# A change to a kernel

A Trainium2 kernel in raw Bass. Each change is traced through the code before it is run; then its result is given, and at the end why.

## The inputs

From the reference program:

~~~python
kernel_name = 'mk_perceiver_d1_seqx_r4_5a2f39'
~~~

The reference program's inputs, by name, type and shape:

~~~text
x: float32 [2, 256, 512]
ctx_2048: float32 [2, 4096, 512]
itok_BxS_0_1023: int32 [2, 256]
L0_xattn_W_kvc: float32 [512, 128]
L0_xattn_W_dq: float32 [512, 192]
L0_xattn_W_uq: float32 [192, 2048]
L0_xattn_W_qr: float32 [192, 1024]
L0_xattn_W_uk: float32 [128, 2048]
L0_xattn_W_kr: float32 [128, 64]
L0_xattn_W_uv: float32 [128, 2048]
L0_xattn_W_o: float32 [2048, 512]
L0_attn_Wq: float32 [512, 1024]
L0_attn_Wk: float32 [512, 512]
L0_attn_Wv: float32 [512, 512]
L0_attn_Wo: float32 [1024, 512]
L0_ffn_w_gate: float32 [1408, 512]
L0_ffn_w_up: float32 [1408, 512]
L0_ffn_w_down: float32 [512, 1408]
L0_ffn_up_reorder_index: int32 [512]
L0_ffn_down_reorder_index: int32 [1408]
~~~

## The kernel

This version passes the check below. Parts that the changes do not touch are left out, as marked.

~~~python
from contextlib import ExitStack
import numpy as np
import concourse.bass as bass
from concourse import mybir
F32 = mybir.dt.float32
BF16 = mybir.dt.bfloat16
I32 = mybir.dt.int32
U32 = mybir.dt.uint32
ALU = mybir.AluOpType
ACT = mybir.ActivationFunctionType
AX = mybir.AxisListType
P = 128
B, S, D = 2, 256, 512
LK = 4096
NT = B * S // P
TPB = S // P
DC = D // P
H, HD, KVC, QC, R = 16, 128, 128, 192, 64
# ... lines 19 to 21 left out
GQ = P // H
NG = P // GQ
GK = WIN * GQ
EIGHT = GK - GQ
XSCALE = 1.0 / float(np.sqrt(np.float32(HD + R)))
NEG = -1e30
NH, NKV, AD = 16, 8, 64
REP = NH // NKV
# ... lines 30 to 40 left out
ROUND = 1.5 * 2.0 ** 14
FP8_MAX = 448.0
EPS = 1e-5
HG = 4
WARM = 2
NP = H // 2
NHG = H // HG
# ... lines 48 to 54 stand in the diff
class Banks:
    def __init__(self, tensors, done, read):
        self.tensors, self.done, self.read = tensors, done, read
        self.n, self.n_done, self.n_read = 0, [0] * len(tensors), [0] * len(tensors)
        self.slots = {}
    def take(self, key):
        assert key not in self.slots, key
        i = self.n % len(self.tensors)
        self.n += 1
        free = (self.read[i], self.n_read[i])
        self.n_done[i] += 1
        self.n_read[i] += 1
        s = Slot(self.tensors[i], free, (self.done[i], self.n_done[i]), (self.read[i], self.n_read[i]))
        self.slots[key] = s
        return s
# ... lines 70 to 77 left out
def units(i):
    return 4 if i % TPB else 2
def unit_no(i, u):
    return i // TPB * 6 + i % TPB * 2 + u
def qsteps(ti, place):
    first = sum(map(sum, QSTEPS[:ti])) + sum(QSTEPS[ti][:place])
    return range(first, first + QSTEPS[ti][place])
def qtops(ti, place):
    return [(j + 2) // 3 for j in qsteps(ti, place) if (j == 0 or j % 3 == 1) and (j + 2) // 3 < NPC]
def turned(ti, point):
    def out(t, place):
        return [j // 3 - 1 for j in qsteps(t, place) if j and j % 3 == 0]
    if point == 0:
        return out(ti - 1, 9)[1:] + out(ti - 1, 10)[1:] if ti else []
    if point == 5:
        return (out(ti, 9) + out(ti, 10))[:1]
    return [p for place in {1: (0, 1), 2: (2, 3), 3: (4, 5), 4: (6, 7, 8)}[point] for p in out(ti, place)]
# ... lines 95 to 102 left out
        self.nc, self.at = nc, at
# ... lines 104 to 108 left out
def build(nc, a, out):
    with ExitStack() as es:
        T, A, V, G, SP = nc.tensor, nc.scalar, nc.vector, nc.gpsimd, nc.sync
        def sem(name):
            return es.enter_context(nc.semaphore(name))
        banks = Banks([es.enter_context(nc.psum_tensor(f"ps{i}", [P, 512], F32)) for i in range(7)],
                      [sem(f"s_ps_done{i}") for i in range(7)], [sem(f"s_ps_read{i}") for i in range(7)])
        obank = Banks([es.enter_context(nc.psum_tensor("psO", [P, 512], F32))], [sem("s_po_done")], [sem("s_po_read")])
        at, ot_at = banks.slots, obank.slots
# ... lines 118 to 122 left out
        useg_i, beg, base = m.put("useg_i", [NT * GQ, NG], I32), m.put("beg", [P, NT]), m.put("base", [P, 3 * NT + 7])
        segi, bstart, qrow = base[:, 0:NT].bitcast(I32), base[:, NT:2 * NT], base[:, 2 * NT:3 * NT]
        first, own4 = base[:, 3 * NT:3 * NT + 3], base[:, 3 * NT + 3:]
# ... lines 126 to 129 left out
        tri = m.put("tri", [P, P])
# ... lines 131 to 142 left out
        m.at = at_vo = at_fold + 4 * DC * NH * AD
        vo = m.put("vo", [P, H * D])
# ... lines 145 to 147 left out
        pat, mtmp = m.put("pat", [NT * GQ, 2 * GK]), m.put("mtmp", [NT * GQ, 4 * GK])
        useg = m.put("useg", [NT * GQ, NG])
        wm.append(m.put("wm2", [P, FI], BF16))
        m.at = at_small + SMALL
# ... lines 152 to 158 left out
        oc = m.put("oc", [P, P * H])
# ... lines 160 to 165 left out
        pt9, kn9, prob9 = m.put("pt9", [P, 4 * P]), m.put("kn9", [P, KVC]), m.put("prob9", [P, NG * GQ])
        assert m.at <= at_kr + 4 * HG * D
        m.at = at_kr + 4 * HG * D
        at_qa = m.at
        qa, qr, kc8 = m.put("qa", [P, P * H]), m.put("qr", [P, P * H // 2]), m.put("kc8", [P, NG * EIGHT])
        assert m.at <= at_qa + 8 * HG * D
        m.at = at_qa + 8 * HG * D
        wqr_lo, tabT = m.put("wqr_lo", [P, H * R]), m.put("tabT", [P, NT * P])
# ... lines 174 to 176 left out
        vw = [Arena(nc, o).put(f"vw{g}", [HD, HG * VOW]) for g, o in enumerate((at_wr0, at_wr2, at_tiles, at_pr))]
# ... lines 178 to 197 left out
        px = [m.put(f"px{i}", [P, 8 * P]) for i in range(3)]
# ... lines 199 to 208 left out
        rden = [m.put(f"rden{i}", [P, 2 * REP]) for i in range(2)]
# ... lines 210 to 213 left out
        ld = {n: sem("s_ld_" + n) for n in (
            "ident", "base", "pat", "useg", "wdq", "x1", "x2", "tab", "wkvc", "wkr", "wqr", "wq", "wk", "wv", "wao", "tri", "cg", "kt9", "qtab", "di",
# ... lines 216 to 226 left out
        s_wkj, s_exp, s_rec, s_prob = (sem(n) for n in ("s_wkj", "s_exp", "s_rec", "s_prob"))
# ... lines 228 to 231 left out
        s_px, s_tri = sem("s_px"), sem("s_tri")
# ... lines 233 to 237 left out
        def take(key, ring=banks):
            ps = ring.take(key)
            if ps.free[1]:
                T.wait_ge(*ps.free)
            return ps
        def pd_at(i):
            return (at if i == NT - 1 else ot_at)["pd", i]
# ... lines 245 to 248 left out
        def by_hq(buf, h0, n, step=1):
            return buf.rearrange("p (g h q) -> p h g q", h=H, q=GQ)[:, h0:h0 + (n - 1) * step + 1:step]
# ... lines 251 to 260 left out
        def rotary_queries(ti, n):
            for c in range(2):
                src = at["qr", ti, n].t[c * R:(c + 1) * R, :].rearrange("p (h g q) -> p h g q", h=4, q=GQ)
                for e in range(2):
                    dst = qr[e * R:(e + 1) * R, :].rearrange("p (g h q) -> p h g q", h=H, q=GQ)
                    yield dst[:, 2 * n + c::4], src[:, :, e * NG // 2:(e + 1) * NG // 2]
        def own_heads(n):
            g = first_group(n)
# ... lines 269 to 276 stand in the diff
                    ins = T.matmul(o, l, rh, start=n == 0, stop=n == len(terms) - 1)
            return ins
        def pe_query_fold(j):
            w = qk[:, j * QKW:(j + 1) * QKW]
            ps = take(("g", j))
            T.wait_ge(ld_qk[j], 16)
            for i in range(2):
# ... lines 284 to 288 left out
        def pe_output_fold(g):
            T.wait_ge(ld_vw[g], 16)
            for i in range(HG):
                w = vw[g][:, i * VOW:(i + 1) * VOW]
                ps = take(("vo", g * HG + i))
                T.matmul(ps.t[:], w[:, 0:KVC], w[:, KVC:], start=True, stop=True).then_inc(ps.done[0], 1)
        def pe_h_transpose(key, made, no):
            ps = take(key)
            T.wait_ge(made, no + 1)
            for k in range(DC):
                ins = T.transpose(ps.t[:, k * P:(k + 1) * P], hN[:, k * P:(k + 1) * P], ident[:])
            ins.then_inc(ps.done[0], 1)
        def pe_window_transposes(ti, s, *places):
            if ti == 0:
# ... lines 303 to 309 stand in the diff
                    ins = T.transpose(ps.t[:, k * P:(k + 1) * P], cg[:, o:o + P], ident[:])
                ins.then_inc(ps.done[0], 1)
        def pe_key_latents(ti, s):
            ps = take(("kl", ti, s))
            for jj in range(3):
                T.wait_ge(*at["wt", ti, 3 * s + jj].read)
            cb = ct[(3 * ti + s) % 2]
            matmuls([(ps.t[:, 0:3 * P], [(wkvc[:, k * KVC:(k + 1) * KVC], cb[:, k * 3 * P:(k + 1) * 3 * P])
                                         for k in range(DC)])]).then_inc(ps.done[0], 1)
        def pe_output_projection(ti, turn):
            po = take(("xo", ti), obank)
            if ti == 0:
                for h in (H - 2, H - 1, 2 * HG - 2, 2 * HG - 1):
                    T.wait_ge(*at["vo", h].read)
            for n in range(4):
                T.wait_ge(*at["oc", ti, n].read)
            for h in range(H):
                if turn and h == H // 2:
                    pe_turn(turned(ti + 1, 4))
                    pe_weights_transposed(ti + 1, 0)
                ins = T.matmul(po.t[:], oc[:, h * P:(h + 1) * P], vo[:, h * D:(h + 1) * D], start=h == 0, stop=h == H - 1)
            ins.then_inc(po.done[0], 1)
        def pe_turn(pieces):
            for p in pieces:
                T.wait_ge(s_wout, p + 1)
                T.wait_ge(s_identb, 1)
                for n, (o, blocks) in enumerate(halves(p)):
                    ps = take(("wq", p, n))
                    pb = ps.t[:].bitcast(BF16)
                    for j in range(blocks):
                        ins = T.transpose(pb[:, j * P:(j + 1) * P], wm[p % 3][:, (o + j) * P:(o + j + 1) * P], identb[:])
                    ins.then_inc(ps.done[0], 1)
        def pe_queries(ti, key, bank, lo, hi, first):
            ps = [take((key, ti, bank + n)) for n in range(2)]
# ... lines 344 to 352 left out
        def pe_cross(ti):
            pe_window_transposes(ti, 0)
            for s in range(3):
                if s < 2:
                    pe_window_transposes(ti, s + 1)
# ... lines 358 to 362 left out
                if s == 0:
                    pe_turn(turned(ti, 0))
            if ti == 0:
# ... lines 366 to 368 left out
                ps = take("tabT")
# ... lines 370 to 372 left out
            pq = take(("qc", ti))
# ... lines 374 to 378 left out
            pe_turn(turned(ti, 1))
            if ti == 0:
                T.wait_ge(s_wkj, 1)
            for s in range(3):
                ps = take(("kr", ti, s))
                T.wait_ge(*at["kl", ti, s].read)
                kv = kc[:, 0:NG * GK].rearrange("p (g j q) -> p j g q", g=NG, j=WIN)
                matmuls([(ps.t[:, jj * P:(jj + 1) * P], [(wkj[:, (3 * s + jj) * P:(3 * s + jj + 1) * P], kv[:, 3 * s + jj])])
                         for jj in range(3)]).then_inc(ps.done[0], 1)
# ... lines 388 to 397 left out
            pe_turn(turned(ti, 2))
            T.wait_ge(s_kc8, ti + 1)
            for n in range(2):
                ps = take(("kn", ti, n))
# ... lines 402 to 405 left out
            ps = take(("kn", ti, 2))
# ... lines 407 to 416 left out
            for half_ in range(2):
                pair = [take(("sc", ti, 2 * half_ + e)) for e in range(2)]
                for e in range(2):
                    first = first_group(2 * half_ + e)
                    T.matmul(pair[e].t[:, 0:4 * GK], eg[:, ti * P:(ti + 1) * P], msk[:, first * GK:(first + 4) * GK], start=True, stop=False)
                for e in range(2):
                    for i in range(4):
                        g = first_group(2 * half_ + e) + i
                        for m in range(2):
                            c = slice(m * 64, (m + 1) * 64)
                            T.matmul(pair[e].t[c, i * GK:(i + 1) * GK], qa[:, g * P:(g + 1) * P][:, c], kc[:, g * GK:g * GK + GK],
                                     start=False, stop=False, tile_position=(0, m * 64))
                for i in range(4):
                    g = 4 * half_ + i
                    for e in range(2):
                        rows = slice(e * R, (e + 1) * R)
                        for m in range(2):
                            c = slice(m * 64, (m + 1) * 64)
                            ins = T.matmul(pair[e].t[c, i * GK:(i + 1) * GK], qr[rows, g * P:(g + 1) * P][:, c], kr[rows, g * GK:g * GK + GK],
                                           start=False, stop=i == 3, tile_position=(e * R, m * 64))
                        if i == 3:
                            ins.then_inc(pair[e].done[0], 1)
            if ti == 0:
                pe_output_fold(1)
            pe_turn(turned(ti, 3))
            if ti == NT - 1:
                pe_h_transpose(("shT", 0), s_hN_s, 0)
            if ti:
                pe_output_projection(ti - 1, True)
            else:
                pe_turn(turned(0, 4))
            for n in range(2):
# ... lines 449 to 471 stand in the diff
        def pe_weights_transposed(ti, half_):
            ps = take(("pT", ti, half_))
            T.wait_ge(s_prob, 4 * ti + 2 * half_ + 2)
            for i in range(4):
# ... lines 476 to 484 stand in the diff
            T.wait_ge(*at["pT", ti, half_].read)
            for i in range(4):
                for e in range(2):
                    b, rows = 4 * half_ + i, slice(e * EIGHT, (e + 1) * EIGHT)
                    T.matmul(ps[e].t[:, i * P:(i + 1) * P], kn[rows, b * P:(b + 1) * P], pt[half_][rows, i * P:(i + 1) * P],
                             start=i == 0, stop=False, tile_position=(e * EIGHT, 0))
        def pe_project_queries(i, n):
            ps = take(("sq", i, n))
# ... lines 493 to 496 left out
        def pe_project_keys(i):
            ps = take(("sk", i))
# ... lines 499 to 502 left out
        def pe_project_values(i):
            ps = take(("sv", i))
# ... lines 505 to 507 left out
        def pe_project_transposes(i):
            for n in range(2):
                ps = take(("skT", i, n))
# ... lines 511 to 514 left out
            for n in range(2):
                ps = take(("sqT", i, n))
# ... lines 517 to 520 left out
        def unit_blocks(i, u):
            if i % TPB:
                return [(kh, kt) for kh in (2 * u, 2 * u + 1) for kt in (i - 1, i)]
            return [(kh, i) for kh in range(4 * u, 4 * u + 4)]
        def pe_scores(i, u):
# ... lines 526 to 529 left out
            ps = [take(("s", i, u, r)) for r in range(REP)]
            ends = [None, None]
            for n, (kh, kt) in enumerate(unit_blocks(i, u)):
                for r in range(REP):
                    h = slice(r * AD, (r + 1) * AD)
                    ends[r] = T.matmul(ps[r].t[:, n * P:(n + 1) * P], kT[kt % 3][h, kh * P:(kh + 1) * P],
                                       qT[i % 2][h, kh * P:(kh + 1) * P], start=True, stop=True, tile_position=(r * AD, 0))
            for r in range(REP):
                ends[r].then_inc(ps[r].done[0], 1)
        def pe_values(i, u):
            x, blocks = px[unit_no(i, u) % 3], unit_blocks(i, u)
            if u == 0:
# ... lines 542 to 554 stand in the diff
                                ins = T.matmul(y.t[m * 64:(m + 1) * 64, (2 * j + r) * VW:(2 * j + r + 1) * VW], x[:, q:q + 64],
                                               v1[kt][:, kh * VW:(kh + 1) * VW], start=(n, kh, kt) == terms[0], stop=(n, kh, kt) == terms[-1],
                                               tile_position=(0, m * 64))
                ins.then_inc(y.done[0], 1)
        def pe_attention_transposes(i):
            for n in range(2):
                ps = take(("yT", i, n))
# ... lines 562 to 565 left out
        def pe_attention_out(i):
            ps = take(("so", i))
# ... lines 568 to 577 left out
        def pe_x_transposes(i):
            ps = take(("xq", i))
# ... lines 580 to 586 left out
        def pe_ffn_in(i, chunks=range(NCH)):
            for c in chunks:
                o, n = chunk(c)
                for key, qw in (("pg", qwg), ("pu", qwu)):
                    ps = take((key, i, c))
# ... lines 592 to 602 left out
        def pe_t_transposes(i, parts=(0, 1)):
            for n in parts:
                o, blocks = tparts(i)[n]
                ps = take(("tq", i, n))
# ... lines 607 to 610 left out
                for j in range(blocks):
                    ins = T.transpose(pb[:, j * P:(j + 1) * P], tq[:, (o + j) * P:(o + j + 1) * P], identb[:])
                ins.then_inc(ps.done[0], 1)
        def pe_ffn_out(i, parts=(0, 1)):
            if 0 in parts:
                take(("pd", i), banks if i == NT - 1 else obank)
# ... lines 617 to 620 left out
            for n in parts:
                o, blocks = tparts(i)[n]
                T.wait_ge(*at["tq", i, n].read)
                for k in range(o, o + blocks):
# ... lines 625 to 627 left out
        def pe_warm():
            T.wait_ge(s_warm, 1)
            for n in range(WARM):
                T.matmul(obank.tensors[0][:], hN[:, 0:P], hN[:], start=True, stop=True)
        def tensor_program():
# ... lines 633 to 643 left out
            pe_turn(turned(NT, 0))
# ... lines 645 to 719 left out
        def copy_out(dst, ps, src):
            A.wait_ge(*ps.done)
            A.activation(dst, src, ACT.Copy).then_inc(ps.read[0], 1)
# ... lines 723 to 725 left out
        def act_output_read(h):
            copy_out(vo[:, h * D:(h + 1) * D], at["vo", h], at["vo", h].t[:])
        def act_cross(ti):
            for m in range(9):
                if on_act("wt", m):
                    cb = ct[(3 * ti + m // 3) % 2]
                    if 3 * ti + m // 3 >= 2:
                        c0 = 3 * ti + m // 3 - 2
                        A.wait_ge(*at["kl", c0 // 3, c0 % 3].done)
                    ps = at["wt", ti, m]
                    copy_out(cb[:].rearrange("p (k j q) -> p k j q", k=DC, j=3)[:, :, m % 3, :], ps,
# ... lines 737 to 742 stand in the diff
            if ti == 1:
                act_quant((1,))
            if ti == 0:
                copy_out(tabT[:], at["tabT"], at["tabT"].t[:])
            pq = at["qc", ti]
            A.wait_ge(*pq.done)
            A.activation(qc[:], pq.t[:, 0:2 * P], ACT.Copy).then_inc(pq.read[0], 1)
            act_turned(turned(ti, 1))
# ... lines 751 to 755 left out
            A.activation(pairs(kc8), kv[:, :, 0:EIGHT].rearrange("p (e i) k -> p e i k", e=2), ACT.Copy)
            A.activation(kc9[:].rearrange("p (g q) -> p g q", g=NG), kv[:, :, EIGHT:], ACT.Copy).then_inc(s_kc8, 1)
            act_quant(qtops(ti, 2) + qtops(ti, 3))
            ps = at["qr", ti, 0]
            A.wait_ge(*ps.done)
            for dst, src in rotary_queries(ti, 0):
                ins = A.activation(dst, src, ACT.Copy)
            ins.then_inc(ps.read[0], 1)
            for n in range(4):
                ps = at["qa", ti, n]
                copy_out(by_hq(qa[:], 8 * (n // 2) + n % 2, 4, 2), ps, ps.t[:].rearrange("p (h g q) -> p h g q", h=4, q=GQ))
# ... lines 767 to 769 left out
            act_turned(turned(ti, 2))
            for n in range(2):
                copy_out(kn[:, n * 512:(n + 1) * 512], at["kn", ti, n], at["kn", ti, n].t[:])
            copy_out(kn9[:], at["kn", ti, 2], at["kn", ti, 2].t[:, 0:P])
            if ti:
                act_quant(qtops(ti, 4) + qtops(ti, 5))
            if ti == 0:
                act_scale(0)
            for n in range(4):
                A.wait_ge(*at["sc", ti, n].read)
                A.activation(pr[n][:], pr[n][:], ACT.Exp, scale=XSCALE).then_inc(s_exp, 1)
# ... lines 781 to 784 left out
                if n:
                    act_quant(qtops(ti, 5 + n))
            act_turned(turned(ti, 3))
            if ti == NT - 1:
                A.wait_ge(*at["qc", NT - 1].done)
                copy_out(hT[:], at["shT", 0], at["shT", 0].t[:])
            act_turned(turned(ti, 4))
            late = [p + 3 for p in turned(ti, 5)]
            pieces = [p for p in qtops(ti, 9) + qtops(ti, 10) if p not in late]
            if ti:
                act_weights_transposed(ti, 0)
# ... lines 796 to 819 stand in the diff
            segs, e = (2, 2 * D) if p < NB else (1, FI)
            w, n = wr[p % 3], e // segs
            A.wait_ge(s_wtop, p + 1)
            for k in range(segs):
                act.inc(A.activation(w[:, k * n:(k + 1) * n], w[:, k * n:(k + 1) * n], ACT.Copy, scale=wst[p % 3][:, 4 + k:5 + k]))
        def act_magnitude(p):
            e = 2 * D if p < NB else FI
            if p >= 3:
                A.wait_ge(put_wb[p % 3], 16 * (p // 3))
            A.wait_ge(act.sem, act.n)
            A.activation(wm[p % 3][:, 0:e], wr[p % 3][:, 0:e], ACT.Abs, scale=2.0 ** 20).then_inc(s_wmag, 1)
        def act_quant(pieces):
            for p in pieces:
                act_scale(p)
                act_magnitude(p)
        def act_turned(pieces):
            for p in pieces:
                last = at["wq", p, len(halves(p)) - 1]
                A.wait_ge(*last.done)
                for n, (o, blocks) in enumerate(halves(p)):
                    ps = at["wq", p, n]
                    copy_out(wm[p % 3][:, o * P:(o + blocks) * P], ps, ps.t[:].bitcast(BF16)[:, 0:blocks * P])
        def act_h_transposed(i):
            A.wait_ge(*at["sv", i - 1].done)
            copy_out(hT[:], at["shT", i], at["shT", i].t[:])
        def act_project_values(i):
            ps = at["sv", i]
            copy_out(v1[i][:].rearrange("p (h w) -> p h w", w=VW)[:, :, 0:AD], ps, ps.t[:].rearrange("p (h d) -> p h d", h=NKV))
        def act_project_transposes(i):
            if i >= 2:
                A.wait_ge(*at["s", i - 2, units(i - 2) - 1, 1].done)
            copy_out(kT[i % 3][:, 0:512], at["skT", i, 0], at["skT", i, 0].t[:])
            copy_out(qT[i % 2][:, 0:512], at["sqT", i, 0], at["sqT", i, 0].t[:])
        def act_unit(i, u):
            no = unit_no(i, u)
            x = px[no % 3]
            if no == 0:
                A.wait_ge(*ot_at["xo", NT - 1].done)
            if no >= 3:
                v, w = [(j, n) for j in range(NT) for n in range(units(j))][no - 3]
                A.wait_ge(*at["y", v, w if v % TPB else 2 * w + 1].done)
            for r in range(REP):
                ps = at["s", i, u, r]
                A.wait_ge(*ps.done)
                A.activation(x[:, r * 512:(r + 1) * 512], ps.t[:], ACT.Tanh, scale=ASCALE / SOFTCAP).then_inc(ps.read[0], 1)
            for r in range(REP):
                A.wait_ge(*at["s", i, u, r].read)
            A.activation(x[:], x[:], ACT.Exp, scale=SOFTCAP).then_inc(s_px, 1)
        def act_attention_out(i):
            if i:
                A.wait_ge(*at["so", i - 1].done)
            copy_out(yT[:, 0:512], at["yT", i, 0], at["yT", i, 0].t[:])
            if i == NT - 1:
                copy_out(yT[:, 512:], at["yT", i, 1], at["yT", i, 1].t[:])
        def act_x_magnitude(i):
# ... lines 875 to 878 left out
            A.activation(xm[:], xf[:], ACT.Abs, scale=xs[i % 2][:, 4:5]).then_inc(s_xmag, 1)
# ... lines 880 to 882 left out
            A.activation(xq[:], xf[:], ACT.Square, scale=float(D) ** -0.5, accum_out=st_f[:, 8:9]).then_inc(s_xsq, 1)
        def act_x_transposed(i):
# ... lines 885 to 888 left out
            if i == NT - 1:
                A.wait_ge(*ps.done)
                A.activation(xqT[:, 0:D // 2], pb[:, 0:D // 2], ACT.Copy).then_inc(s_xhalf, 1)
                copy_out(xqT[:, D // 2:], ps, pb[:, D // 2:D])
            else:
                copy_out(xqT[:], ps, pb[:, 0:D])
# ... lines 895 to 899 left out
        def act_t_magnitude(i):
# ... lines 901 to 903 left out
            for n, (o, blocks) in enumerate(tparts(i)):
                e = slice(o * P, (o + blocks) * P)
                A.activation(tm[:, e], t[:, e], ACT.Abs, scale=ts[i % 2][:, 4:5]).then_inc(s_tmag, 1)
                if n:
                    A.wait_ge(s_tmag, 2 * i + n + 1)
                    A.wait_ge(s_tscale, i + 1)
                    A.activation(t[:, e], t[:, e], ACT.Copy, scale=ts[i % 2][:, 1:2]).then_inc(s_tscaled, 1)
        def act_t_transposed(i, parts=(0, 1)):
            if i:
                A.wait_ge(*ot_at["pd", i - 1].done)
            for n in parts:
                o, blocks = tparts(i)[n]
                ps = at["tq", i, n]
                copy_out(tqT[:, o * P:(o + blocks) * P], ps, ps.t[:].bitcast(BF16)[:, 0:blocks * P])
        def scalar_program():
# ... lines 919 to 925 left out
            act_turned(turned(NT, 0))
            act_h_transposed(1)
            act_project_transposes(0)
# ... lines 929 to 932 left out
            act_project_transposes(1)
            act_attention_out(0)
            act_unit(1, 0)
            act_unit(1, 1)
            act_unit(1, 2)
            act_x_magnitude(0)
            act_unit(1, 3)
# ... lines 940 to 947 stand in the diff
            act_unit(2, 1)
            act_x_magnitude(1)
            act_t_transposed(0)
            act_x_transposed(1)
            act_project_values(3)
            act_attention_out(2)
            act_project_transposes(3)
# ... lines 955 to 977 left out
        def dve_layer_norm(xin, st, hN, var, rstd, made, no):
# ... lines 979 to 983 left out
            V.wait_ge(rstd, no + 1)
            V.tensor_scalar(hN[:], xin, st[:, 6:7], st[:, 9:10], ALU.subtract, ALU.mult).then_inc(made, 1)
        def dve_rope(ps, heads, cs, sn_, ra_, rb_, signal):
# ... lines 987 to 991 left out
            V.tensor_tensor(av, xv, cs.unsqueeze(1).to_broadcast([P, heads, AD]), ALU.mult).then_inc(signal, 1)
            V.tensor_tensor(bv[:, :, 0:hf], xv[:, :, hf:2 * hf], sn_[:, 0:hf].unsqueeze(1).to_broadcast([P, heads, hf]),
                            ALU.mult).then_inc(signal, 1)
            V.tensor_tensor(bv[:, :, hf:2 * hf], xv[:, :, 0:hf], sn_[:, hf:2 * hf].unsqueeze(1).to_broadcast([P, heads, hf]),
                            ALU.mult).then_inc(ps.read[0], 1)
        def dve_output_projection(ti):
            xin, po = x1[:, ti * D:(ti + 1) * D], ot_at["xo", ti]
            V.wait_ge(*po.done)
            V.tensor_tensor(xin, po.t[:], xin, ALU.add).then_inc(po.read[0], 1)
        def dve_indices():
            V.wait_ge(ld["base"], 16)
            dve.inc(V.tensor_scalar(beg[:], segi, -float(LOOKBACK), 0.0, ALU.add, ALU.max))
            V.wait_ge(dve.sem, dve.n)
            V.scalar_tensor_tensor(idx0[:], beg[:, 0:1].to_broadcast([P, 3]), float(LK - WIN), first, ALU.min, ALU.add).then_inc(s_idx, 1)
            V.scalar_tensor_tensor(idxc[:], beg[:], float(LK - WIN), bstart, ALU.min, ALU.add).then_inc(s_idx, 1)
            V.scalar_tensor_tensor(idxq[:], beg[:], float(LK - WIN), qrow, ALU.min, ALU.subtract, reverse1=True).then_inc(s_idx, 1)
        def dve_selection():
            V.wait_ge(ld["ident"], 16)
            V.wait_ge(s_zero, 1)
            V.tensor_copy(eg[0:NT * GQ, :].rearrange("p (t h q) -> p t h q", t=NT, h=H),
                          ident[0:NT * GQ, 0:NT * GQ].rearrange("p (t q) -> p t q", t=NT).unsqueeze(2).to_broadcast([NT * GQ, NT, H, GQ])).then_inc(s_eg, 1)
# ... lines 1013 to 1021 left out
        def dve_masks(blocks):
            shape = [NT * GQ, 4, GK]
            for b in blocks:
                tv = mtmp[:].rearrange("p (g k) -> p g k", k=GK)
                dve.inc(V.tensor_tensor(tv, pat[:, GK:].unsqueeze(1).to_broadcast(shape),
                                        useg[:, 4 * b:4 * (b + 1)].unsqueeze(2).to_broadcast(shape), ALU.subtract))
                V.wait_ge(dve.sem, dve.n)
                dve.inc(V.scalar_tensor_tensor(mtmp[:], mtmp[:], float(LOOKBACK), mtmp[:], ALU.add, ALU.mult))
                V.wait_ge(dve.sem, dve.n)
                dve.inc(V.tensor_scalar(mtmp[:], mtmp[:], 0.0, NEG, ALU.is_gt, ALU.mult))
                V.wait_ge(dve.sem, dve.n)
                ins = V.tensor_tensor(msk[0:NT * GQ, 4 * b * GK:4 * (b + 1) * GK].rearrange("p (g k) -> p g k", k=GK)[:, :, 0:GK], tv,
                                      pat[:, 0:GK].unsqueeze(1).to_broadcast(shape), ALU.add)
# ... lines 1035 to 1039 left out
        def dve_key_rotations():
# ... lines 1041 to 1046 left out
            for c in range(2):
                dve.inc(V.tensor_tensor(wv5[:, :, c], tv[:, :, c, :].unsqueeze(2).to_broadcast([P, WIN, 2, R // 2]),
                                        wkr[:, c * R:(c + 1) * R].rearrange("p (h d) -> p h d", h=2).unsqueeze(1).to_broadcast([P, WIN, 2, R // 2]),
                                        ALU.mult))
# ... lines 1051 to 1057 left out
        def dve_rotary_keys(ti):
# ... lines 1059 to 1061 left out
            gq_n = NG // 2 * GQ
            for s in range(3):
                ps = at["kr", ti, s]
                V.wait_ge(*ps.done)
                for c, buf in enumerate((kr, krb)):
                    rows = slice(c * R, (c + 1) * R)
                    src = ps.t[rows, 0:3 * P].rearrange("p (j n) -> p j n", j=3)
                    for e in range(2):
                        half_ = slice(e * gq_n, (e + 1) * gq_n)
                        tb = tabT[rows, ti * P:(ti + 1) * P][:, half_].unsqueeze(1).to_broadcast([R, 3, gq_n])
                        dst = buf[e * R:(e + 1) * R, 0:NG // 2 * GK].rearrange("p (g j q) -> p j g q", j=WIN, q=GQ)[:, 3 * s:3 * s + 3]
                        ins = V.tensor_tensor(dst, src[:, :, half_], tb, ALU.mult)
# ... lines 1074 to 1089 left out
        def dve_cross(ti):
# ... lines 1091 to 1133 left out
                dve_output_fold(3)
            for place in (4, 5):
                dve_quant(ti, place)
            if ti == NT - 1:
                dve_self_norm(0)
            for n in range(4):
                p, s, ps = pr[n], sm[n], at["sc", ti, n]
# ... lines 1141 to 1147 stand in the diff
                V.tensor_tensor(pv, sv, s[:, 0:4].unsqueeze(2).to_broadcast([P, 4, GK]), ALU.subtract).then_inc(ps.read[0], 1)
                dve_quant(ti, 6 + n)
                if ti == 0 and n == 3:
                    dve_output_read(HG + 1)
                    dve_output_read(HG + 3)
                V.wait_ge(s_exp, 4 * ti + n + 1)
                dve.inc(V.tensor_reduce(s[:, 4:8], pv, AX.X, ALU.add))
# ... lines 1155 to 1159 left out
            if ti:
                V.wait_ge(*ot_at["xo", ti - 1].done)
            for n in (1, 3):
                copy_in(own_heads(n), at["oc", ti, n], at["oc", ti, n].t[:].rearrange("p (g h q) -> p g h q", h=H, q=GQ))
        def dve_piece_top(p):
# ... lines 1165 to 1176 left out
            V.tensor_scalar(wsc[:, o:o + segs], s[:, 0:segs], -1.0 / FP8_MAX, None, ALU.mult).then_inc(s_wsc, 1)
            V.wait_ge(dve.sem, dve.n)
            V.tensor_scalar(s[:, 4:4 + segs], s[:, 2:2 + segs], FP8_MAX, None, ALU.mult).then_inc(s_wtop, 1)
# ... lines 1180 to 1211 left out
        def dve_project_transposes(i):
            if i >= 2:
                V.wait_ge(*at["s", i - 2, units(i - 2) - 1, 1].done)
            copy_in(kT[i % 3][:, 512:1024], at["skT", i, 1], at["skT", i, 1].t[:])
            copy_in(qT[i % 2][:, 512:1024], at["sqT", i, 1], at["sqT", i, 1].t[:])
        def dve_values(i, pair):
            y, rd = at["y", i, pair], rden[pair % 2]
            if i and pair == 0:
                V.wait_ge(*at["yT", i - 1, 1].done)
            V.wait_ge(*y.done)
            yv = y.t[:, 0:2 * REP * VW].rearrange("p (h w) -> p h w", w=VW)
            dve.inc(V.reciprocal(rd[:], y.t[:, AD:AD + (2 * REP - 1) * VW + 1:VW]))
            V.wait_ge(dve.sem, dve.n)
            V.tensor_tensor(yn[:, pair * 256:(pair + 1) * 256].rearrange("p (h d) -> p h d", d=AD), yv[:, :, 0:AD],
                            rd[:].unsqueeze(2).to_broadcast([P, 2 * REP, AD]), ALU.mult).then_inc(y.read[0], 1)
# ... lines 1227 to 1230 left out
        def dve_attention_add(i):
# ... lines 1232 to 1235 left out
            dve.inc(V.scalar_tensor_tensor(xo, ps.t[:], 1.0, xo, ALU.mult, ALU.add, accum_out=st_f[:, 6:7]))
            V.wait_ge(dve.sem, dve.n)
            V.tensor_scalar(st_f[:, 7:8], st_f[:, 6:7], 1.0 / D, None, ALU.mult).then_inc(ps.read[0], 1)
        def dve_x_norm(i):
# ... lines 1240 to 1253 left out
            V.tensor_scalar(w[:, 4:5], w[:, 1:2], FP8_MAX * 2.0 ** 20, None, ALU.mult).then_inc(s_xtop, 1)
            dve.inc(V.tensor_scalar(w[:, 2:3], w[:, 1:2], FP8_MAX, None, ALU.mult))
            V.wait_ge(dve.sem, dve.n)
            dve.inc(V.tensor_scalar(xy[:], xf[:], w[:, 2:3], None, ALU.mult))
        def dve_x_scale(i):
            w = xs[i % 2]
            V.wait_ge(s_rstd_f, i + 1)
            V.tensor_scalar(w[:, 3:4], w[:, 0:1], st_f[:, 9:10], -1.0 / FP8_MAX, ALU.mult, ALU.mult).then_inc(s_xscale, 1)
# ... lines 1262 to 1271 left out
        def dve_up(i, chunks=range(NCH)):
# ... lines 1273 to 1280 left out
            for c in chunks:
# ... lines 1282 to 1286 left out
                V.scalar_tensor_tensor(g[c][:, 0:n], ps.t[:, 0:n], xs[i % 2][:, 3:4], wsg[:, o:o + n],
                                       ALU.mult, ALU.mult).then_inc(ps.read[0], 1)
                ps = at["pu", i, c]
                V.wait_ge(*ps.done)
                V.scalar_tensor_tensor(t[:, o:o + n], ps.t[:, 0:n], xs[i % 2][:, 3:4], wsu[:, o:o + n],
                                       ALU.mult, ALU.mult).then_inc(ps.read[0], 1)
        def dve_gates(i, chunks=range(NCH)):
            for c in chunks:
# ... lines 1295 to 1297 left out
                V.tensor_tensor(t[:, o:o + n], t[:, o:o + n], g[c][:, 0:n], ALU.mult).then_inc(s_gated, 1)
                V.wait_ge(s_gated, NCH * i + c + 1)
                dve.inc(V.tensor_reduce(tops[:, c:c + 1], t[:, o:o + n], AX.X, ALU.max, apply_absolute_value=True))
        def dve_t_top(i):
# ... lines 1302 to 1311 left out
            V.tensor_scalar(w[:, 4:5], w[:, 3:4], FP8_MAX * 2.0 ** 20, None, ALU.mult).then_inc(s_ttop, 1)
            V.tensor_scalar(w[:, 1:2], w[:, 3:4], FP8_MAX, None, ALU.mult).then_inc(s_tscale, 1)
            dve.inc(V.tensor_scalar(w[:, 2:3], w[:, 0:1], -1.0 / FP8_MAX, None, ALU.mult))
        def dve_t_round(i, parts=(0, 1)):
            w = ts[i % 2]
            for n in parts:
                o, blocks = tparts(i)[n]
                if i:
                    V.wait_ge(*at["tq", i - 1, min(n, 1)].done)
                e, y = slice(o * P, (o + blocks) * P), ty[:, 0:blocks * P]
                if 2 * i + n:
                    V.wait_ge(s_tq, 2 * i + n)
                if n == 0:
                    V.wait_ge(s_tscale, i + 1)
                    dve.inc(V.tensor_scalar(y, t[:, e], w[:, 1:2], None, ALU.mult))
# ... lines 1327 to 1335 left out
        def dve_finish(i):
# ... lines 1337 to 1344 left out
            if i == NT - 1:
                parts = [slice(n * D // 2, (n + 1) * D // 2) for n in range(2)]
                for c in parts:
                    dve.inc(V.scalar_tensor_tensor(o[:, c], po.t[:, c], ts[i % 2][:, 2:3], wsd[:, c], ALU.mult, ALU.mult))
                for n, c in enumerate(parts):
                    V.wait_ge(dve.sem, dve.n + n - 1)
                    V.tensor_tensor(o[:, c], o[:, c], xin[:, c], ALU.add).then_inc(s_ot, 1)
            else:
                V.scalar_tensor_tensor(o[:], po.t[:], ts[i % 2][:, 2:3], wsd[:], ALU.mult, ALU.mult).then_inc(po.read[0], 1)
# ... lines 1354 to 1358 left out
        def vector_program():
# ... lines 1360 to 1370 left out
            dve_project_transposes(0)
# ... lines 1372 to 1379 left out
            dve_project_transposes(1)
# ... lines 1381 to 1383 left out
            dve_x_norm(0)
            dve_values(1, 0)
            dve_self_rope(2, 1)
            dve_x_round(0)
            dve_values(1, 1)
            dve_self_norm(3)
            dve_self_rope(2, 2)
# ... lines 1391 to 1398 stand in the diff
            dve_t_round(0)
            dve_attention_add(1)
            dve_x_norm(1)
            dve_values(2, 0)
            dve_values(2, 1)
            dve_self_rope(3, 1)
            dve_x_round(1)
# ... lines 1406 to 1411 left out
            dve_project_transposes(3)
# ... lines 1413 to 1441 left out
        def pool_rstd(st, var, rstd, no):
            v = 10 if st is st_f else 8
            G.wait_ge(var, no + 1)
            G.tensor_tensor(st[:, 9:10], st[:, v:v + 1], half[:], ALU.pow).then_inc(rstd, 1)
        def pool_gather(ti):
            G.wait_ge(*at["wt", ti - 1, 8].done)
            G.indirect_dma_start(cg[:], None, a["ctx"].rearrange("b s d -> (b s) d"),
                                 bass.IndirectOffsetOnAxis(ap=idxc[:, ti:ti + 1], axis=0)).then_inc(ld["cg"], 16)
        def pool_first_gather():
            G.wait_ge(s_idx, 1)
            for k in range(3):
                G.indirect_dma_start(cg[:, 3 * k * D:3 * (k + 1) * D], None, a["ctx"].rearrange("b s d -> (b s) d"),
                                     bass.IndirectOffsetOnAxis(ap=idx0[:, k:k + 1], axis=0)).then_inc(ld_cg0[k], 16)
        def pool_cross(ti):
            pool_rstd(st, s_var, s_rstd, ti)
            if ti == 0:
                G.wait_ge(*at["vo", HG - 1].done)
                pool_rows(0)
                pool_rows(1)
                G.wait_ge(ld_vw[1], 16)
            if ti + 1 < NT:
                pool_gather(ti + 1)
            for place in range(4):
                pool_quant(ti, place)
            pool_quant(ti, 4)
            pool_quant(ti, 5)
            if ti == NT - 1:
                pool_rstd(st_s, s_var_s, s_rstd_s, 0)
            for n in range(4):
# ... lines 1471 to 1476 stand in the diff
                                rec.to_broadcast([P, 4, GQ]), ALU.mult).then_inc(s_prob, 1)
                if ti == 0 and n == 1:
                    G.wait_ge(*at["vo", 2 * HG - 1].done)
                    pool_rows(2)
                pool_quant(ti, 6 + n)
            pool_quant(ti, 10)
        def pool_rows(p):
            if p >= 3:
                G.wait_ge(s_wout, p - 2)
            else:
                G.wait_ge(ld["di"], 16)
            G.indirect_dma_start(wr[p % 3][:, 0:2 * D], None, a["w_gu"],
# ... lines 1489 to 1493 left out
        def pool_self_rope(i, n):
# ... lines 1495 to 1498 left out
            G.wait_ge(s_srot, 2 * j + 2)
            G.wait_ge(*ps.read)
            if n == 0:
                if i:
                    G.wait_ge(*at["skT", i - 1, 1].done)
                G.tensor_tensor(kn2[:].rearrange("p (h c d) -> p h c d", h=8, c=2), av.unsqueeze(2).to_broadcast([P, 8, 2, AD]),
                                bv.unsqueeze(2).to_broadcast([P, 8, 2, AD]), ALU.add).then_inc(s_sn, 1)
            else:
                if i:
                    G.wait_ge(*at["sqT", i - 1, n - 1].done)
                G.tensor_tensor(sn[:, (n - 1) * 512:n * 512], sa[j % 2][:], sbb[j % 2][:], ALU.add).then_inc(s_sn, 1)
        def pool_mask(i, u):
            no = unit_no(i, u)
# ... lines 1512 to 1525 stand in the diff
            G.memset(eg[:], 0.0).then_inc(s_zero, 1)
            pool_first_gather()
            G.wait_ge(s_idx, 3)
            for ti in range(NT):
                G.indirect_dma_start(qtab[:, ti * P:(ti + 1) * P], None, a["rtab"],
                                     bass.IndirectOffsetOnAxis(ap=idxq[:, ti:ti + 1], axis=0)).then_inc(ld["qtab"], 16)
            for ti in range(NT):
                pool_cross(ti)
            G.wait_ge(*at["kn", NT - 1, 2].done)
            for v in v1:
                ins = G.memset(v[:].rearrange("p (x w) -> p x w", w=VW)[:, :, AD:], 1.0)
# ... lines 1537 to 1587 left out
        def sync_program():
            SP.dma_start(base[:], a["base"]).then_inc(ld["base"], 16)
# ... lines 1590 to 1596 left out
            SP.dma_start(kt9[:], a["ktab"].rearrange("j d -> (j d)").unsqueeze(0).to_broadcast([P, WIN * R])).then_inc(ld["kt9"], 16)
# ... lines 1598 to 1610 left out
            SP.dma_start(tri[:], a["tri"]).then_inc(ld["tri"], 16)
# ... lines 1612 to 1627 left out
            for j, (w, name) in enumerate(((qwg, "qwg"), (qwu, "qwu"))):
                SP.dma_start(w[:].rearrange("p (c f) -> p c f", c=NB), qrows[:, :, j * D:(j + 1) * D].rearrange("c p f -> p c f")).then_inc(ld[name], 16)
            SP.dma_start(qwd[:].rearrange("p (c f) -> p c f", c=DC), qdown.rearrange("c p f -> p c f")).then_inc(ld["qwd"], 16)
            SP.wait_ge(*ot_at["xo", NT - 1].done)
# ... lines 1632 to 1634 left out
            SP.dma_start(wsg[:].rearrange("p (c q) -> p c q", c=NB), sv[0:1].to_broadcast([P, NB, P])).then_inc(ld["wsg"], 16)
            SP.dma_start(wsu[:].rearrange("p (c q) -> p c q", c=NB), sv[1:2].to_broadcast([P, NB, P])).then_inc(ld["wsu"], 16)
            SP.dma_start(wsd[:], scales[2 * NB:, :].rearrange("c p -> (c p)").unsqueeze(0).to_broadcast([P, D])).then_inc(ld["wsd"], 16)
# ... lines 1638 to 1652 left out
def constants():
# ... lines 1654 to 1662 left out
    own = np.where((np.arange(GK)[None, :] % GQ) == (q[:, None] % GQ), 0.0, NEG)
    place = np.broadcast_to(np.arange(GK) // GQ, (P, GK))
    return {
        "eye": np.eye(P, dtype=f),
        "tri": np.triu(np.ones((P, P), f)),
# ... lines 1668 to 1670 left out
        "pat": np.concatenate([own, place], axis=1)[:NT * GQ].astype(f),
# ... lines 1672 to 1680 left out
def turned_heads(w):
    return w.reshape(w.shape[0], H, HD).transpose(2, 1, 0)
def layouts(inputs):
# ... lines 1684 to 1688 left out
    start = np.broadcast_to(tiles // TPB * LK, (P, NT))
    base = np.concatenate([start, LK + tiles[None, :] % TPB * P + q[:, None], np.broadcast_to(np.arange(3) * 3, (P, 3)),
                           q[:, None] // GQ % 4 == np.arange(4)], axis=1)
    dq, kr = by_rows(inputs["L0_xattn_W_dq"]), inputs["L0_xattn_W_kr"]
    return {
        "base": np.concatenate([tok.T.copy().view(np.float32), base.astype(np.float32)], axis=1),
        "useg": tok.reshape(NT, NG, GQ).transpose(0, 2, 1).reshape(NT * GQ, NG),
# ... lines 1696 to 1714 left out
~~~

## The check

Each version is built for the chip and then run in the instruction-level simulator with its race detector on. The run must end, and the outputs must be finite and agree with the reference within bounds. A version can fail by a data race, a semaphore race, a deadlock, NaN or inf, wrong values, a read of memory that it has not written, or a refusal by the build. The simulator fills memory that was never written with NaN and refuses most reads of bytes that still belong to an earlier tile.

## Change 1, to the kernel above

~~~diff
--- before.py
+++ after.py
@@ -48,7 +48,7 @@
 PW = 3 * P
 QKW, VOW = PW + 2 * KVC, KVC + D
 SMALL = 19264
-QSTEPS = [[0, 0, 0, 0, 1, 1, 0, 0, 0, 0, 0], [1, 1, 1, 0, 1, 1, 1, 1, 1, 0, 5]] + [[3, 1, 1, 0, 1, 1, 1, 1, 1, 0, 5 + t] for t in range(2)]
+QSTEPS = [[0, 0, 0, 0, 1, 1, 0, 0, 0, 0, 0]] + [[1, 1, 1, 0, 1, 1, 1, 1, 1, 1, 6]] * 2 + [[1, 1, 1, 0, 1, 1, 1, 1, 1, 0, 6]]
 class Slot:
     def __init__(self, t, free, done, read):
         self.t, self.free, self.done, self.read = t, free, done, read
@@ -269,8 +269,8 @@
             return oc[:].rearrange("p (h g q) -> p g h q", h=H, q=GQ)[:, g:g + 4]
         def pairs(buf):
             return buf[:].rearrange("p (i e k) -> p e i k", e=2, k=EIGHT)
-        def p9_at(ti):
-            return (at if ti else ot_at)["p9", ti]
+        def p9_at(ti, half_):
+            return (at if ti else ot_at)["p9", ti, half_]
         def matmuls(parts):
             for o, terms in parts:
                 for n, (l, rh) in enumerate(terms):
@@ -303,7 +303,7 @@
                 T.wait_ge(ld_cg0[s], 16)
             elif s == 0:
                 T.wait_ge(ld["cg"], 16 * (ti + 1))
-            for jj in places or range({1: 2, 2: 1, 3: 1}.get(ti, 0) if s == 0 else 0, 3):
+            for jj in places or range({1: 3, 2: 1, 3: 1}.get(ti, 0) if s == 0 else 0, 3):
                 ps = take(("wt", ti, 3 * s + jj))
                 for k in range(DC):
                     o = (3 * s + jj) * D + k * P
@@ -449,23 +449,28 @@
                 T.wait_ge(*at["kn", ti, n].read)
             if ti == 0:
                 pe_weights_transposed(ti, 0)
+                pe_ninth_transposed(ti, 0)
                 pe_attend(ti, 0)
-                pe_window_transposes(1, 0, 0)
+                for jj in range(3):
+                    pe_window_transposes(1, 0, jj)
+                pe_attend_ninth(ti, 0, (0, 1))
                 pe_weights_transposed(ti, 1)
-                pe_ninth_transposed(ti)
-                pe_window_transposes(1, 0, 1)
+                pe_ninth_transposed(ti, 1)
                 pe_attend(ti, 1)
+                pe_attend_ninth(ti, 1, (2, 3))
             else:
                 pe_weights_transposed(ti, 1)
-                pe_ninth_transposed(ti)
+                pe_ninth_transposed(ti, 1)
                 pe_attend(ti, 0)
                 pe_turn(turned(ti, 5))
                 pe_attend(ti, 1)
                 if ti + 1 < NT:
                     pe_window_transposes(ti + 1, 0, 0)
+                pe_attend_ninth(ti, 1, (0, 2, 1, 3))
+        def pe_attend_ninth(ti, half_, banks_):
             T.wait_ge(*at["kn", ti, 2].read)
-            T.wait_ge(*p9_at(ti).read)
-            for n in (0, 2, 1, 3):
+            T.wait_ge(*p9_at(ti, half_).read)
+            for n in banks_:
                 ps, o = at["oc", ti, n], first_group(n) * GQ
                 T.matmul(ps.t[:], kn9[o:o + 4 * GQ, :], pt9[o:o + 4 * GQ, :], start=False, stop=True,
                          tile_position=(o, 0)).then_inc(ps.done[0], 1)
@@ -476,9 +481,9 @@
                 b = 4 * half_ + i
                 ins = T.transpose(ps.t[:, i * P:(i + 1) * P], prob[:, b * P:(b + 1) * P], ident[:])
             ins.then_inc(ps.done[0], 1)
-        def pe_ninth_transposed(ti):
-            ps = take(("p9", ti), banks if ti else obank)
-            T.wait_ge(s_prob, 4 * ti + 4)
+        def pe_ninth_transposed(ti, half_):
+            ps = take(("p9", ti, half_), banks if ti else obank)
+            T.wait_ge(s_prob, 4 * ti + 2 * half_ + 2)
             T.transpose(ps.t[:, 0:P], prob9[:], ident[:]).then_inc(ps.done[0], 1)
         def pe_attend(ti, half_):
             ps = [take(("oc", ti, 2 * half_ + e)) for e in range(2)]
@@ -542,13 +547,13 @@
                 T.wait_ge(*at["sv", i].read)
             if i == 0 and u == 0:
                 T.wait_ge(s_v1, 1)
+            T.wait_ge(s_tri, unit_no(i, u) + 1)
             khs = sorted({kh for kh, kt in blocks})
             for pair in range(khs[0] // 2, khs[-1] // 2 + 1):
                 y = take(("y", i, pair))
-                for r in range(REP):
-                    T.wait_ge(s_tri, REP * unit_no(i, u) + r + 1)
-                    for j in range(2):
-                        terms = [(n, kh, kt) for n, (kh, kt) in enumerate(blocks) if kh == 2 * pair + j]
+                for j in range(2):
+                    terms = [(n, kh, kt) for n, (kh, kt) in enumerate(blocks) if kh == 2 * pair + j]
+                    for r in range(REP):
                         for n, kh, kt in terms:
                             for m in range(2):
                                 q = r * 512 + n * P + m * 64
@@ -737,6 +742,8 @@
                              ps.t[:].rearrange("p (k q) -> p k q", k=DC))
                 if m == 4:
                     act_turned(turned(ti, 0))
+                if m == 2 and ti:
+                    act_quant([p + 3 for p in turned(ti - 1, 5) if p + 3 in qtops(ti - 1, 10)])
                 if m % 3 == 2 and m > 2:
                     act_quant(qtops(ti, m // 3 - 1))
             copy_out(hT[:], at["hT", ti], at["hT", ti].t[:])
@@ -796,24 +803,33 @@
             act_quant(pieces[:1])
             for p in pieces[1:]:
                 act_scale(p)
+            if ti == 0:
+                act_ninth(ti, 0)
+                act_attended(ti, 0)
             act_weights_transposed(ti, 1)
-            ps = p9_at(ti)
-            A.wait_ge(*ps.done)
-            if ti == 0:
-                A.wait_ge(ld["base"], 16)
-            for n in range(4):
-                ins = A.activation(pt9[:, n * P:(n + 1) * P], ps.t[:, 0:P], ACT.Copy, scale=own4[:, n:n + 1])
-            ins.then_inc(ps.read[0], 1)
+            act_ninth(ti, 1)
             for p in pieces[1:]:
                 act_magnitude(p)
             act_turned(turned(ti, 5))
             if ti:
+                act_attended(ti, 0)
+            act_attended(ti, 2)
+            if ti == 0:
+                act_magnitude(0)
+        def act_ninth(ti, half_):
+            ps = p9_at(ti, half_)
+            A.wait_ge(*ps.done)
+            if ti + half_ == 0:
+                A.wait_ge(ld["base"], 16)
+            if ti == 0 and half_:
+                A.wait_ge(*at["oc", 0, 1].done)
+            for n in range(4):
+                ins = A.activation(pt9[:, n * P:(n + 1) * P], ps.t[:, 0:P], ACT.Copy, scale=own4[:, n:n + 1])
+            ins.then_inc(ps.read[0], 1)
+        def act_attended(ti, n):
+            if ti and n == 0:
                 A.wait_ge(*ot_at["xo", ti - 1].done)
-            for n in (0, 2):
-                copy_out(own_heads(n), at["oc", ti, n], at["oc", ti, n].t[:].rearrange("p (g h q) -> p g h q", h=H, q=GQ))
-            act_quant([p for p in qtops(ti, 9) + qtops(ti, 10) if p in late])
-            if ti == 0:
-                act_magnitude(0)
+            copy_out(own_heads(n), at["oc", ti, n], at["oc", ti, n].t[:].rearrange("p (g h q) -> p g h q", h=H, q=GQ))
         def act_weights_transposed(ti, n):
             copy_out(pt[n][:], at["pT", ti, n], at["pT", ti, n].t[:])
         def act_scale(p):
@@ -940,8 +956,8 @@
             act_x_transposed(0)
             act_project_values(2)
             act_h_transposed(3)
+            act_project_transposes(2)
             act_silu(0)
-            act_project_transposes(2)
             act_attention_out(1)
             act_t_magnitude(0)
             act_unit(2, 0)
@@ -1141,7 +1157,7 @@
                 sv = ps.t[:, 0:4 * GK].rearrange("p (g k) -> p g k", g=4)[:, :, 0:GK]
                 pv = p[:].rearrange("p (g k) -> p g k", g=4)
                 if ti:
-                    V.wait_ge(*p9_at(ti - 1).done)
+                    V.wait_ge(*p9_at(ti - 1, 1).done)
                 V.wait_ge(*ps.done)
                 dve.inc(V.tensor_reduce(s[:, 0:4], sv, AX.X, ALU.max))
                 V.wait_ge(dve.sem, dve.n)
@@ -1391,8 +1407,8 @@
             dve_values(1, 2)
             dve_up(0)
             dve_values(1, 3)
+            dve_project_transposes(2)
             dve_gates(0)
-            dve_project_transposes(2)
             dve_t_top(0)
             dve_self_rope(3, 0)
             dve_attention_out(1)
@@ -1471,6 +1487,8 @@
                 pv = pr[n][:].rearrange("p (g k) -> p g k", g=4)
                 G.wait_ge(s_rec, 4 * ti + n + 1)
                 o, rec = first_group(n), sm[n][:, 8:12].unsqueeze(2)
+                if ti == 0 and n == 2:
+                    G.wait_ge(*p9_at(0, 0).done)
                 G.tensor_tensor(pairs(prob)[:, n % 2, n // 2 * 4:n // 2 * 4 + 4], pv[:, :, 0:EIGHT],
                                 rec.to_broadcast([P, 4, EIGHT]), ALU.mult)
                 G.tensor_tensor(prob9[:, o * GQ:(o + 4) * GQ].rearrange("p (g q) -> p g q", g=4), pv[:, :, EIGHT:],
@@ -1512,14 +1530,12 @@
             G.wait_ge(s_px, no + 1)
             if no == 0:
                 G.wait_ge(ld["tri"], 16)
-            for r in range(REP):
-                x = px[no % 3][:, r * 512:(r + 1) * 512]
-                if i % TPB:
-                    x = x.rearrange("p (h k q) -> p h k q", k=2, q=P)[:, :, 1, :]
-                    G.tensor_tensor(x, x, tri[:].unsqueeze(1).to_broadcast([P, 2, P]), ALU.mult).then_inc(s_tri, 1)
-                else:
-                    x = x.rearrange("p (h q) -> p h q", q=P)
-                    G.tensor_tensor(x, x, tri[:].unsqueeze(1).to_broadcast([P, 4, P]), ALU.mult).then_inc(s_tri, 1)
+            if i % TPB:
+                x = px[no % 3][:].rearrange("p (h k q) -> p h k q", k=2, q=P)[:, :, 1, :]
+                G.tensor_tensor(x, x, tri[:].unsqueeze(1).to_broadcast([P, 4, P]), ALU.mult).then_inc(s_tri, 1)
+            else:
+                x = px[no % 3][:].rearrange("p (h q) -> p h q", q=P)
+                G.tensor_tensor(x, x, tri[:].unsqueeze(1).to_broadcast([P, 8, P]), ALU.mult).then_inc(s_tri, 1)
         def gpsimd_program():
             G.memset(half[:], -0.5)
             G.memset(msk[:], 0.0)
~~~

### Trace

1. Hunks in order.
- `QSTEPS`: how many quantisation steps j fall in each of 11 places per tile; moves tops, magnitudes and turns (`wr`, `wm`, `s_wtop`, `s_wmag`, `s_wout`).
- `p9_at` gains `half_`; keys become `("p9", ti, half_)`.
- Window range for ti=1, s=0 becomes `range(3, 3)`.
- PE end of `pe_cross`: at ti=0 there are two ninth transposes, three early window transposes and a split `pe_attend_ninth`.
- `pe_ninth_transposed` waits on `s_prob` by half.
- `pe_values`: one `s_tri` wait per unit; r and j loops swapped.
- ACT: late `act_quant` moves to m==2 of the next tile; `act_ninth`/`act_attended` split (`pt9`, `oc`).
- ACT and DVE: `project_transposes(2)` moves ahead of silu/gates.
- DVE waits on `p9_at(ti - 1, 1)`.
- Pool: wait at ti=0, n=2; `pool_mask` is one operation on `px`.

2. Step totals. Old rows sum to 2+13+15+16=46; new rows to 2+15+15+14=46, so j still ends at 45. Row 1: places 0,1,2 = 2,3,4; 4..9 = 5..10; 10 = 11..16. Row 2 starts at 17, with place 9 = 25 and place 10 = 26..31. Row 3 starts at 32, with place 10 = 40..45.
Tops: ti=1 has 2,3,4,5,6; ti=2 has 7,8,9,10,11; ti=3 has 12,13,14. Turns: ti=1 has 0,1,2 and [3] at point 5; ti=2 has [4] at point 0, then 5,6,7 and [8]; ti=3 has [9], 10,11,12 and [13]; the tail has [14]. Every piece appears once.

3. Does ACT treat every piece once and in order? Piece 0 is at the end of ti=0, and `act_quant((1,))` is in ti=1. For ti=1, `late` = [6] and `pieces` = [4,5]. Piece 6 runs at ti=2, m==2: `turned(1, 5)`=[3], and 6 is in `qtops(1, 10)`=[5,6]. At ti=3, piece 11 comes likewise from [8]. At ti=1, `turned(0, 5)` is empty; after ti=3 the late number is 16, no piece. `s_wmag` therefore rises in piece order.

4. Can piece 6 block? `act_magnitude(6)` waits `put_wb[0]` at 32, the store of piece 3, turned by `act_turned(turned(1, 5))` earlier on ACT. `act_scale(6)` waits `s_wtop` 7, from j=16 in ti=1 place 10. Piece 4 is turned only at m==4, and piece 6 uses slot 0, not slot 1. Place 9 is walked by DVE and Pool (`6 + n`, n=3) and by ACT in `pieces`. The bodies of the DVE/Pool steps are left out; the printed waits form no cycle.

5. PE ring at ti=0. Let `pT0` be take k. The takes before it are sc0..3 = k-8..k-5 and vo4..7 = k-4..k-1. Now oc0=k+1, oc1=k+2, wt(1,0..2)=k+3..k+5, pT1=k+6, oc2=k+7, oc3=k+8. With 7 banks, the windows need vo4, vo5, vo6 read, pT1 needs vo7, oc2 needs pT0, and oc3 needs oc0. DVE reads vo5 and vo7 at n=3, waiting only on scores and exponentials. The reader of vo4 and vo6 is in left-out lines.
Does oc3 wait on itself? `act_attended(0, 0)` reads oc0 after `pe_attend_ninth(ti, 0, (0, 1))` increments its done, and both precede PE's second `pe_attend`. ACT's path there (`act_ninth(0, 0)`) needs p9(0,0) and the load of `base`. No cycle.

6. Pool's new wait: `G.wait_ge(*p9_at(0, 0).done)` at n=2. PE needs `s_prob` 2, incremented at n=1 before this wait, plus sc1 and kn reads. PE passes `pe_output_fold(1)` on sc and older reads, none of them behind Pool n=2. The wait completes, and it orders the n=2 write of `prob9` after the whole-tile transpose.

7. The psO bank: p9(0,0), p9(0,1), then xo(0). Each take waits for the previous read, and `ins.then_inc(ps.read[0], 1)` follows the fourth ACT read. `pt9` rewrite at half 1: `A.wait_ge(*at["oc", 0, 1].done)` comes after the ninth matmuls of oc0 and oc1. The Trainium skill's TensorE page states that matmuls complete in program order, so oc1 covers oc0. At ti=1, `act_ninth` needs p9(1,1), behind every ti=0 matmul.

8. `prob9` contents at p9(0,0). `T.transpose(ps.t[:, 0:P], prob9[:], ident[:])` reads all 128 columns, but Pool has written only those of n=0 and n=1. With `pairs(prob)[:, n % 2, n // 2 * 4...]`, first groups are 0, 8, 4, 12, so the written columns are 0-31 and 64-95. Columns 32-63 and 96-127 have no write under this name at ti=0 yet.
Do they reach a result? In `in.T @ identity`, output row m depends only on input column m. ACT scales per partition, so rows stay separate. The matmuls for n=0 and n=1 contract rows 0-31 and 64-95 only. Half 1 rewrites all of `pt9` from complete columns before n=2,3. No used value is touched.
Whether the bytes were ever written depends on what the arena laid there before; `assert m.at <= at_kr + 4 * HG * D` shows a region sized for reuse, but the earlier tenant is left out. Fresh bytes would be NaN on an intermediate. This stays open as a risk.

9. `prob` for half 0: i = 0..3, e = 0,1 fills columns 0..511, exactly the blocks b = 0..3 of `pT0`. Complete.

10. DVE at ti≥1 waits p9(ti-1, 1).done, which needs `s_prob` 4·ti, so all four Pool reads of `pr` are over and the transposes of `prob` precede it. For ti≥1 only half 1 of p9 is taken, and `4 * ti + 4` is unchanged.

11. Windows of tile 1: three calls with places (0,), (1,), (2,) take keys 0, 1, 2; the later call's range is empty, so no key is taken twice. Their readers are cross(1) on ACT/DVE. Take k+9 needs oc1, read by DVE before its cross(1); k+10 needs wt(1,0). Open oc0/oc1 accumulations sit in other banks, so a transpose's clearing of bits does not touch them.

12. `pool_mask`: `px` has 1024 columns. Odd tiles: (h k q) = 4×2×128, k=1 is the diagonal block for both r. Even tiles: 8×128. One increment per unit matches `unit_no(i, u) + 1`. In `pe_values`, each (j, r) region closes before the next start, so the skill's PSUM warning about a second `first_mm` clearing an open group does not bite. The last `ins` still ends the tile.

13. `project_transposes(2)`: kT[2], qT[0]; wait on s(0,1,1).done covers readers of qT[0]. PSUM readers keep their relative order and go ahead of silu/gates. The PE and Pool positions are partly left out; DVE reached skT(2) before `dve_t_top(0)` already, so PE's tq(0) cannot stand before it.

14. Weighing. No wait cycle, lost increment or unordered pair is found. The riskiest access is the half-written `prob9` read: ordering closes by the new Pool wait, values by the 32-row contraction, and initialisation rests on unseen overlay. The forecast is a pass, with the uninitialised read as the main alternative.

Verdict before the run: it passes the check (chance of passing: 66 in 100).

### Result

The version passed the check. It also gave the right result on a Trainium2 chip.

## Why change 1 passed

A near version failed with a data race:

~~~text
RaceCondition: Single-core race (core 0)
WRITE(prob9_111) without proper synchronization with prior op READ(prob9_111) which is PE instruction #253, but this WRITE is only synchronized with PE instructions through #248.
Prior Instruction I-531 :  PE Matmult wait:S[s_prob]>=2 out=[dt.float32@psO_set:[[512, 128], [1, 128]]] in=[dt.float32@ident_49_set:[[128, 128], [1, 128]], dt.float32@prob9_111_set:[[128, 128], [1, 128]]] start_tensor_calc=True stop_tensor_calc=True is_transpose=True tile_size=(128, 128) tile_position=(0, 0)  update:S[s_po_done]++1
[cut]
~~~

From that version to this one:

~~~diff
--- before.py
+++ after.py
@@ -1488,4 +1488,6 @@
                 G.wait_ge(s_rec, 4 * ti + n + 1)
                 o, rec = first_group(n), sm[n][:, 8:12].unsqueeze(2)
+                if ti == 0 and n == 2:
+                    G.wait_ge(*p9_at(0, 0).done)
                 G.tensor_tensor(pairs(prob)[:, n % 2, n // 2 * 4:n // 2 * 4 + 4], pv[:, :, 0:EIGHT],
                                 rec.to_broadcast([P, 4, EIGHT]), ALU.mult)
~~~

The delicate place is the first-tile ninth transpose, now taken twice. `pe_ninth_transposed(ti, half_)` starts at `s_prob` 2, yet `T.transpose(ps.t[:, 0:P], prob9[:], ident[:])` reads all 128 columns. Pool then writes more of `prob9` at n=2. The line `G.wait_ge(*p9_at(0, 0).done)` under `if ti == 0 and n == 2` holds that write until the transpose completes; n=3 follows on Pool.

Without it, the near version failed exactly there. The message names the PE transpose with `wait:S[s_prob]>=2` and `update:S[s_po_done]++1` as the prior READ, #253, while the `prob9` WRITE is synchronised only through #248. The rule, from the message, is that a write over bytes another engine reads needs a synchronisation covering that read.

The old kernel transposed once, at `4 * ti + 4`, after all four writes. Writes of the next tile were held by DVE's wait on the previous p9's `done`, which stands ahead of `s_exp` and `s_rec`. That wait remains for half 1.

No cycle is seen in the printed waits: of Pool's `s_prob` counts, PE needs only 2 for this transpose, raised at n=1, and the bank reads it also needs (step 6) do not stand behind Pool's n=2. The n=2 and n=3 columns are unused in half 0: its ninth matmuls contract the n=0 and n=1 rows, and half 1 rewrites `pt9` after `at["oc", 0, 1].done`. Wrong values from the near race on a chip are therefore unlikely, not run.

The trace in hindsight. Step 6 decided it, by tying Pool's new wait to the whole-tile read; step 7 closed the `pt9` rewrite. Step 8's doubt about unwritten `prob9` columns is settled for this checker: the run raised no complaint, though the arena's earlier tenant is unprinted. Its column ranges were inferred, since `first_group` is left out. Steps 4, 5 and 13 also rested partly on left-out lines: the quantisation bodies, the reader of vo4 and vo6, and PE's order; the pass bears them out.

To carry over. When one transpose of a buffer is split into an earlier partial pass that still reads the whole buffer, check that the producer's later writes, even to columns the pass does not use, wait for its completion.
